# A change to a kernel

A Trainium2 kernel in Tile. Each change is traced through the code before it is run; then its result is given, and at the end why.

## The inputs

From the reference program:

~~~python
kernel_name = 'mk_gnn_preln_d1_gnn_r16_0e191d'
~~~

The reference program's inputs, by name, type and shape:

~~~text
x: float32 [3125, 768]
src: int32 [53125]
dst: int32 [53125]
L0_gnn_W1: float32 [768, 1024]
L0_gnn_a_src1: float32 [4, 256]
L0_gnn_a_dst1: float32 [4, 256]
L0_gnn_b1: float32 [1024]
L0_gnn_g1: float32 [1024]
L0_gnn_be1: float32 [1024]
L0_gnn_Wr1: float32 [768, 1024]
L0_gnn_br1: float32 [1024]
L0_gnn_W2: float32 [1024, 768]
L0_gnn_a_src2: float32 [1, 768]
L0_gnn_a_dst2: float32 [1, 768]
L0_gnn_b2: float32 [768]
L0_gnn_g2: float32 [768]
L0_gnn_be2: float32 [768]
L0_gnn_Wr2: float32 [1024, 768]
L0_gnn_br2: float32 [768]
~~~

## The kernel

This version passes the check below. Parts that the changes do not touch are left out, as marked.

~~~python
from contextlib import ExitStack
from itertools import count
import concourse.bass as bass
import concourse.tile as tile
from concourse import mybir
from concourse.bass import ds
from concourse.masks import make_identity
from concourse._compat import with_exitstack
F32 = mybir.dt.float32
F32R = mybir.dt.float32r
BF16 = mybir.dt.bfloat16
F8 = mybir.dt.float8e4
I32 = mybir.dt.int32
I16 = mybir.dt.int16
AF = mybir.ActivationFunctionType
OP = mybir.AluOpType
AX = mybir.AxisListType
PSUM = bass.MemoryType.PSUM
DRAM = bass.MemoryType.DRAM
DVE = mybir.EngineType.DVE
# ... lines 21 to 26 left out
J = 17
S = J * 128
QUARTERS = [(0,), (0,), (0,), (0,), (0, 1), (1,), (1,), (1,), (1, 2), (2,), (2,), (2,), (2, 3), (3,), (3,), (3,), (3,)]
# ... lines 30 to 33 left out
FROM = [0, 5, 9, 13]
POS = [FROM[j % 4] + j // 4 for j in range(J)]
# ... lines 36 to 61 left out
):
    nc = tc.nc
    N, D = x.shape
    E = src.shape[0]
    H, C1 = a_src1.shape
    HC = H * C1
    C2 = W2.shape[1]
    P = 128
    NB = -(-N // P)
    LAST = N - (NB - 1) * P
    Q = 125
    F = E // Q
    NK1, NK2 = D // 128, HC // 128
    R2 = C2 + 2
# ... lines 76 to 82 stand in the diff
    NG = n_late // 2
    late_in = [late[2 * i:2 * i + 2] for i in range(NG)]
    late_in[-1] += late[2 * NG:]
    WIDE = 2 * P + LAST
    assert late[-1] == NB - 1 and n_late % 2 == 1
    JL = 4 * -(-LAST // 32)
    NQ = 4 * NB
    W = WIN + 64
    EV = -(-E // 32)
    assert F * Q == E and NQ <= 128 and N < CODE - 2 and (NB + 1) * P * CODE < 1 << 24
    def rows_of(b):
        return P if b < NB - 1 else LAST
    def cols_of(i):
        return sum(rows_of(b) for b in late_in[i])
    def tiles_of(b):
        return J if b < NB - 1 else JL
# ... lines 99 to 105 stand in the diff
    h1T_d = dram.tile([NB, 128, NK2, P], F32, name="h1T_d")
    alo1_d = dram.tile([128 * J, 2 * H * NB], F32, name="alo1_d")
    pk_d = dram.tile([EV * 32 + W], I32, name="pk_d")
    views_d = dram.tile([EV, W], I32, name="views_d")
    rel16_d = dram.tile([NB * S], I16, name="rel16_d")
    src16_d = dram.tile([NB * S], I16, name="src16_d")
    slo16_d = dram.tile([NB * S], I16, name="slo16_d")
    keep_d = dram.tile([H * NB, S + 2], BF16, name="keep_d")
    hot_d = dram.tile([NB, 128, WIN], F8, name="hot_d")
    parts_d = dram.tile([2, C2], F32, name="parts_d")
# ... lines 116 to 123 left out
    iota_i = const.tile([128, 128], I32, name="iota_i")
# ... lines 125 to 127 left out
    node_i = const.tile([128, 1], I32, name="node_i")
# ... lines 129 to 134 left out
    idx_s = const.tile([128, NB * J], I32, name="idx_s")
# ... lines 136 to 144 left out
    asad1 = const.tile([P, NB, 2 * H], F32, name="asad1")
# ... lines 146 to 150 left out
        return bass.AP(tensor=vec.tensor, offset=vec.offset, ap=[[0, parts], [1, n]])
# ... lines 152 to 158 left out
    def store_rows(q, dst_, b, t):
        for o, e in pieces(b):
            q.dma_start(dst_[b * P + o:b * P + e, :], t[o:e])
# ... lines 162 to 165 left out
    def split_biases(pool):
# ... lines 167 to 171 left out
        hi = pool.tile([128, C2 // 128], F32R, name="ball_hi")
        nc.vector.tensor_copy(hi, v)
        lo = pool.tile([128, C2 // 128], F32R, name="ball_lo")
        nc.vector.tensor_sub(lo, v, hi.bitcast(F32))
        for i, t in enumerate((hi, lo)):
# ... lines 177 to 181 left out
    def divided(pool, v, shape, name, by=P):
        t = pool.tile(shape, F32, name=name + "t")
        nc.vector.tensor_scalar(t, v, 1.0 / by, -0.5 + 0.5 / by, op0=OP.mult, op1=OP.add)
        ti = pool.tile(shape, I32, name=name + "i")
# ... lines 186 to 190 left out
        nc.vector.tensor_scalar(up, t, float(by), None, op0=OP.is_ge)
# ... lines 192 to 196 left out
    def edge_list(ep, pe):
        d_i = ep.tile([Q, F + 1], I32, name="d_i")
        nc.sync.dma_start(d_i[:, :F], dst.rearrange("(p f) -> p f", f=F))
        nc.sync.dma_start(d_i[:Q - 1, F:], dst.rearrange("(p f) -> p f", f=F)[1:, 0:1])
# ... lines 201 to 207 stand in the diff
        nc.vector.memset(pad, NB * P * CODE)
        nc.sync.dma_start(pk_d[E:], pad)
        yield
        d_f = ep.tile([Q, F + 1], F32, name="d_f")
        nc.vector.tensor_copy(d_f, d_i)
        s_f = ep.tile([Q, F], F32, name="s_f")
# ... lines 214 to 225 stand in the diff
        yield
        cnt = ep.tile([Q, NQ + 3], F32, name="cnt")
        first = ep.tile([Q, 1], I32, name="first")
        nc.vector.tensor_scalar(first, d_i[:, 0:1], 5, None, op0=OP.logical_shift_right)
        mark = ep.tile([Q, 6], F32, name="marks")
        for i in range(3):
            nc.vector.tensor_scalar(mark[:, i:i + 1], first, float(i + 1), None, op0=OP.add)
# ... lines 233 to 239 stand in the diff
        nc.vector.tensor_scalar(cnt[:, :NT], iota_f[:Q, :NT], mark[:, 2:3], float(F), op0=OP.is_ge, op1=OP.mult)
        part = ep.tile([Q, NT], F32, name="part")
        for i in range(2):
            nc.vector.tensor_scalar(part, iota_f[:Q, :NT], mark[:, i:i + 1], below[:, i:i + 1],
                                    op0=OP.is_equal, op1=OP.mult)
# ... lines 245 to 251 stand in the diff
        nc.vector.scalar_tensor_tensor(cnt[:, NT + 1:], below[:, 0:1], 2.0, cnt[:, NT + 1:], op0=OP.mult, op1=OP.add)
        ones = ep.tile([Q, 1], F32, name="ones")
        nc.vector.memset(ones, 1.0)
# ... lines 255 to 286 left out
        nc.vector.tensor_reduce(flag_f, bad, axis=AX.X, op=OP.max)
        nc.vector.tensor_copy(flag, flag_f)
        at = ep.tile([1, NQ], I32, name="at")
        nc.vector.tensor_scalar(at, over, 0.0, float(E - 1), op0=OP.max, op1=OP.min)
        low = ep.tile([1, NQ], I32, name="low")
        nc.vector.tensor_scalar(low, at, 31, None, op0=OP.bitwise_and)
        two = ep.tile([1, 2, NQ], F32, name="two")
        nc.vector.tensor_copy(two[:, 1], low)
        nc.vector.tensor_scalar(at, at, 5, None, op0=OP.logical_shift_right)
# ... lines 296 to 302 left out
    def windows(pe):
        with tc.tile_pool(name="cw", bufs=1, side="right", reuse_waits="tile") as ep:
            n = NQ
            w = ep.tile([n, W], I32, name="w_in")
            nc.gpsimd.indirect_dma_start(
                out=w, out_offset=None, in_=views_d[:, :],
                in_offset=bass.IndirectOffsetOnAxis(ap=view[:n, 0:1], axis=0))
# ... lines 310 to 314 left out
            q_i = ep.tile([128, 1], I32, name="q_i")
# ... lines 316 to 320 left out
            nc.vector.scalar_tensor_tensor(back[:n], back[:n], 32.0 * CODE, ahead_s[:n], op0=OP.mult, op1=OP.subtract)
            tails = ep.tile([n, P], I32, name="tails")
            nc.vector.memset(tails, 0)
            yield
            a = ep.tile([n, W], I32, name="w_a")
            m = ep.tile([n, W], I32, name="w_m")
            nc.vector.tensor_scalar(a, w, base[:n], None, op0=OP.subtract)
# ... lines 328 to 333 left out
            t = ep.tile([n, W + 32], I32, name="w_t")
            nc.vector.memset(t[:, W:], 0)
            yield
            s = 1
            while s <= 32:
                nc.vector.tensor_scalar(m, w, s * CODE, None, op0=OP.bitwise_and)
                nc.vector.scalar_tensor_tensor(t[:, :W], m, 0.0, w, op0=OP.is_gt, op1=OP.mult)
                nc.vector.tensor_sub(a, w, t[:, :W])
                nc.vector.tensor_add(w, a, t[:, s:s + W])
                if s in (2, 8):
                    yield
                s *= 2
            v = w[:, :WIN]
            nc.vector.tensor_scalar(a[:, :WIN], v, 0.0, back[:n], op0=OP.is_gt, op1=OP.mult)
            nc.vector.tensor_add(v, v, a[:, :WIN])
            nc.sync.dma_start(tails[1:], w[:n - 1, 512:WIN])
# ... lines 350 to 353 left out
            nc.vector.tensor_scalar(m[:, :WIN], m[:, :WIN], 1.0, 0.0, op0=OP.subtract, op1=OP.max)
# ... lines 355 to 358 left out
            nc.vector.tensor_scalar(r16[:, 0], m[:, :WIN], 1.0, None, op0=OP.subtract)
# ... lines 360 to 363 left out
        with tc.tile_pool(name="wn", bufs=1, side="right", reuse_waits="tile") as ep:
# ... lines 365 to 368 left out
            for _ in range(4):
                yield
            for t, to in ((k16, rel_s), (s16, idx_s)):
# ... lines 372 to 374 left out
                pt = pe.tile([128, 512], F32, name="pe")
# ... lines 376 to 379 left out
                nc.vector.tensor_copy(to.rearrange("p (b j) -> p j b", j=J),
                                      pt[:, :J * NB].rearrange("p (j b) -> p j b", b=NB))
            hi_i = ep.tile([128, NB * J], I32, name="hi_i")
            nc.vector.tensor_scalar(hi_i, idx_s, P.bit_length() - 1, None, op0=OP.logical_shift_right)
            for o, e, j in CLASSES:
                nc.vector.tensor_copy(hi_s.rearrange("p (b j) -> p b j", j=J)[:, :, o:e],
                                      hi_i.rearrange("p (b j) -> p b j", j=J)[:, :, j::4])
# ... lines 387 to 392 left out
    def last_slots(pool, upto):
        nc.vector.tensor_scalar(upto, upto, -1.0, 0.0, op0=OP.add, op1=OP.max)
        nc.vector.tensor_scalar(upto, upto, float(S - 1), None, op0=OP.min)
        yield
        j, p = divided(pool, upto, [128, NB], "ul", 128)
        yield
        nc.vector.scalar_tensor_tensor(p, p, float(J), j, op0=OP.mult, op1=OP.add)
        q, r = divided(pool, j, [128, NB], "um", 4)
        yield
        nc.vector.scalar_tensor_tensor(p, q, -3.0, p, op0=OP.mult, op1=OP.add)
        nc.vector.scalar_tensor_tensor(q, r, 3.0, p, op0=OP.mult, op1=OP.add)
        nc.vector.tensor_scalar(r, r, 1.0, None, op0=OP.min)
# ... lines 405 to 420 stand in the diff
    def norm_steps(pool, z, n, apart=1):
        f = n // 2
        P = z.shape[0]
# ... lines 424 to 428 left out
        for _ in range(apart):
# ... lines 430 to 432 left out
        for _ in range(apart // 2 + 1):
# ... lines 434 to 451 left out
    def one_hot(pool, list_, n, name, bufs=3):
# ... lines 453 to 459 left out
    def own_products(heads, pp, oh, tabd_b, bufs=1):
        n = 6 * heads
        pd = pp.tile([128, 512], F32, name="pd", bufs=bufs)[:, :J * n]
        for c in range(WIN // 128):
            o = FROM[c % 4] + c // 4
            nc.tensor.matmul(pd[:, o * n:(o + 4) * n], oh[:, c * 128:(c + 1) * 128],
                             tabd_b.rearrange("p q t v -> p (q t v)"), start=(c == 0), stop=True,
                             skip_group_check=True)
# ... lines 468 to 486 left out
    def rows_and_slots(heads, pp, tag, bufs):
        R, G = heads * NB, group_of(heads)
# ... lines 489 to 507 left out
    def weights(heads, own, al, alo, keep, sr, xs, pp, nq, fill, steps):
        R = heads * NB
# ... lines 510 to 527 left out
        for _ in to_rows(al, xs):
# ... lines 529 to 537 left out
        for _ in to_slots(bw, lambda js, p: nc.vector.tensor_max(m[:, js], p, a_s[:, js])):
# ... lines 539 to 548 left out
        for i, _ in enumerate(to_rows(al, xs)):
# ... lines 550 to 553 left out
        for i, _ in enumerate(to_slots(xs, lambda js, p: nc.scalar.activation(alo[:, js, heads:, :], p, AF.Copy))):
# ... lines 555 to 557 left out
    def sums(heads, cols, table, al, alo_d, ahead, lag, gp, ap, pp, end, more, pace, first=None, delay=0.0):
# ... lines 559 to 591 left out
        def ask(b):
            ao = asked[b] = ap.tile([128, 2 * heads, NB], F32, name="ao", bufs=3)
            nc.gpsimd.indirect_dma_start(
                out=ao.rearrange("p v b -> p (v b)"), out_offset=None, in_=alo_d[:, :],
                in_offset=bass.IndirectOffsetOnAxis(ap=at_last[:, b:b + 1], axis=0))
        turns = count()
        owns = {}
        def fetch(b, k):
            got = {}
            for j in ROUNDS[k]:
# ... lines 602 to 604 left out
                nc.gpsimd.indirect_dma_start(
                    out=g, out_offset=None, in_=table[:, :],
                    in_offset=bass.IndirectOffsetOnAxis(ap=idx_s[:, b * J + j:b * J + j + 1], axis=0))
# ... lines 608 to 617 left out
        def weights_of(b, j):
            c = b * J + j
            lo, hi = 32 * QUARTERS[j][0], 32 * QUARTERS[j][-1] + 32
# ... lines 621 to 626 left out
        with tc.manual_schedule(engines={PE, ACT, DVE}):
            ready = fetch(0, 0)
            for b in range(NB):
                pa = pp.tile([P, 2, 512], F32, name="pa", bufs=2)
                opened = set()
                last_q = (rows_of(b) - 1) // 32
                for k, js in enumerate(ROUNDS):
# ... lines 634 to 638 left out
                    for o in range(0, width, n):
                        for q, w, g in made:
                            to = (o // f, q)
                            nc.tensor.matmul(pa[32 * q:32 * q + 32, o // f, o % f:o % f + n], w[:, o // cols, :],
                                             g[:, o:o + n], start=to not in opened, stop=False,
                                             skip_group_check=True)
                            opened.add(to)
# ... lines 646 to 650 left out
                running.append(finish(b, owns.pop(b), pa))
            k = 0
            while running:
# ... lines 654 to 660 stand in the diff
        g1_c = mp.tile([128, NK2], F32, name="g1_c")
        be1_c = mp.tile([128, NK2], F32, name="be1_c")
        keep1 = mp.tile([H * NB, S + 2], BF16, name="keep1")
        with tc.tile_pool(name="h0", bufs=1) as hp, tc.tile_pool(name="pm1", bufs=1, space=PSUM) as pm1, \
                ExitStack() as right, tc.manual_schedule(engines={PE}):
            w1 = mp.tile([128, NK1, W1C], F32, tag="W", name="w1")
            ring = mp.tile([128, NK1 * HC // D, D], F32, tag="B", name="ring")
            AHEAD = NK1 * HC // D
            h0, groups, later_in = {}, [], {}
            so = right.enter_context(tc.tile_pool(name="so1", bufs=1, side="right"))
# ... lines 671 to 678 stand in the diff
                def fetch(b):
                    load_rows(nc.sync, ring[:, b % AHEAD], x, b)
                found = {}
                def stats(b):
                    P = rows_of(b)
# ... lines 684 to 692 left out
                def normal(b):
                    P = rows_of(b)
                    xt = ring[:P, b % AHEAD]
                    mv, sd = found.pop(b)
                    rstd = dp.tile([P, 1], F32, name="bn_rs", bufs=4)
                    nc.vector.reciprocal(rstd, sd)
                    nc.vector.tensor_scalar(xt, xt, mv[:, 0:1], rstd, op0=OP.subtract, op1=OP.mult)
                def flip(b):
                    r = rows_of(b)
                    if b in late:
# ... lines 703 to 709 stand in the diff
                        if i % GB == 0:
                            groups.append(hp.tile([128, NK1, GB * P], F32, name=f"h0g{i // GB}"))
                        h0[b] = groups[-1][:, :, i % GB * P:i % GB * P + P]
                    xt = ring[:r, b % AHEAD]
                    for k0 in range(0, NK1, 3):
                        pt = pp.tile([128, 4, 128], F32, name="pt", bufs=3)
                        for k in range(3):
                            nc.tensor.transpose(pt[:, k, :r], xt[:, (k0 + k) * 128:(k0 + k + 1) * 128],
                                                ident[:r, :r])
                        nc.scalar.activation(h0[b][:, k0:k0 + 3, :], pt[:, :3, :r], AF.Relu)
                    if b + AHEAD < NB:
                        fetch(b + AHEAD)
                    for i in range(NG):
# ... lines 723 to 771 stand in the diff
                        for i, a in enumerate((a_src2, a_dst2)):
                            nc.sync.dma_start(ab2[:, i, :], bcast(a, C2, 128))
                        w2k = {}
                        def get(k):
                            if k < NK2:
                                w2k[k] = fp.tile([128, C2], F32, name="w2k")
                                nc.sync.dma_start(w2k[k], W2[k * 128:(k + 1) * 128, :])
                        get(0)
                        get(1)
                        yield
                        for k in range(NK2):
# ... lines 783 to 786 left out
                            get(k + 2)
                            if k % 2:
                                yield
                def own_lookups():
                    with tc.tile_pool(name="sd1", bufs=1, side="right", reuse_waits="tile") as sb:
# ... lines 792 to 795 left out
                        def table(b0, b1):
                            n = b1 - b0
                            part = parts_of(sb, asad1[:, b0:b1].rearrange("p b v -> p (b v)"), n * 2 * H, "own%d" % b0)
                            t = sb.tile([P, n, 4, 3, 2 * H], BF16, name="tabd%d" % b0)
                            v = lambda i: part[:, i, :].rearrange("p (b v) -> p b v", v=2 * H)
                            by_quarter(t, v, n, H)
                            for i in range(3):
                                nc.vector.tensor_copy(tabs[:, i, :, b0:b1], v(i)[:, :, :H].rearrange("p b h -> p h b"))
                            for b in range(b0, b1):
                                tabd[b] = t[:, b - b0]
                        cuts = [0, 5, 10, 15, 20, NB]
                        upto = dict(zip(cuts[:-1], cuts[1:]))
                        for b in range(NB + 1):
                            if b < NB:
                                ohs[b] = one_hot(sb, ds_.pop(b), WIN, "ohd")
                                if b + 3 < NB:
                                    ds_[b + 3] = window(sb, b + 3)
                                hot = sb.tile([128, WIN], F8, name="hot", bufs=3)
                                nc.scalar.activation(hot, ohs[b], AF.Copy, accum_out=cnt[:, b:b + 1], saturate=False)
                                nc.sync.dma_start(hot_d[b], hot)
                            if b in upto:
                                assert known >= upto[b]
                                table(b, upto[b])
# ... lines 819 to 825 stand in the diff
                listed = False
                def beside():
                    nonlocal listed
                    with tc.tile_pool(name="fa", bufs=1, side="right", reuse_waits="tile") as ap:
                        abs1 = folded(ap, H, C1, a_src1, a_dst1, nc.sync)
                        yield
                        yield from fold(abs1, w1, NK1, H, C1, w1[:, :, HC:])
                    with tc.tile_pool(name="el", bufs=1, side="right", reuse_waits="tile") as ep:
                        yield from edge_list(ep, pp)
                    yield from windows(pp)
                    listed = True
                    yield from fold_w2()
                    yield from own_lookups()
                work = beside()
                quota = {-2: 1, -1: 0, 0: 1, 1: 2, 2: 2}
                pace = {0: 0, 1: 2, 2: 4, 3: 4, 4: 3}
                LEAD = 3
                for b in range(2):
                    fetch(b)
                for b in range(-1 - LEAD, NB):
                    if b == -1 - LEAD:
                        nc.vector.memset(w1[:, :, 0:HC:C], 0.0)
# ... lines 848 to 853 stand in the diff
                    if b > 3 and b + LEAD + 1 < NB:
                        stats(b + LEAD + 1)
                    if 0 <= b + LEAD < NB:
                        normal(b + LEAD)
                    if b >= 0:
                        flip(b)
                    if b <= 3 and b + LEAD + 1 < NB:
                        stats(b + LEAD + 1)
                    n = quota.get(b, 1 if b > 0 else 0)
                    some(work, n - n // 2)
                    if b > 3:
                        while known < min(b, 2 * (b - 3)):
                            next(narrow_)
                    some(wide_, pace.get(b, 3 if 8 < b < 13 else 2 if b in (6, 15) else 1) if b > 0 else 0)
                    some(work, n // 2)
                some(narrow_, 1)
                some(narrow_, 1)
                assert known == NB
                while not listed:
                    some(wide_, 1)
                    some(work, 1)
                wr1 = mp.tile([128, NK1, HC], F32, tag="B", name="wr1")
                for k in range(NK1):
                    nc.sync.dma_start(wr1[:, k, :], Wr1[k * 128:(k + 1) * 128, :])
                def early():
                    for gi in range(EARLY):
                        for m in range(NK2):
                            if m % 2 == 0:
                                rt = hp.tile([128, GB, 2, P], F32, name="rt", bufs=2)
                            pm = pm1.tile([128, 512], F32, name="pm", bufs=3)
                            for k in range(NK1):
                                nc.tensor.matmul(pm, wr1[:, k, m * 128:(m + 1) * 128], groups[gi][:, k, :],
                                                 start=(k == 0), stop=(k == NK1 - 1))
                                if k == NK1 - 1:
                                    nc.scalar.activation(rt[:, :, m % 2, :], pm.rearrange("p (b n) -> p b n", n=P),
# ... lines 889 to 892 left out
                                yield
                fill = early()
                split_biases(mp)
# ... lines 896 to 907 stand in the diff
            with tc.tile_pool(name="pq1", bufs=1, space=PSUM) as pp, tc.manual_schedule(engines={ACT, DVE}):
                with tc.tile_pool(name="sb1", bufs=1) as sb:
                    n = J * H * NB
                    pick = scr[:, :n].rearrange("p (j h b) -> p j h b", h=H, b=NB)
                    def ends_of_lists():
                        of_i = sb.tile([128, 128], I32, name="of_i")
# ... lines 914 to 919 left out
                        same = sb.tile([128, 128], F32, name="same")
# ... lines 921 to 927 left out
                        held_p = pp.tile([128, 512], F32, name="pq", bufs=4)
                        nc.tensor.matmul(held_p[:NB, :4], cnt, mine_f, start=True, stop=True)
                        held = sb.tile([NB, 4], F32, name="held")
                        nc.vector.tensor_copy(held, held_p[:NB, :4])
                        yield
                        begin = sb.tile([NB, 4], F32, name="begin")
                        nc.vector.memset(begin, 0.0)
                        for q in range(3):
                            nc.vector.tensor_add(begin[:, q + 1:q + 2], begin[:, q:q + 1], held[:, q:q + 1])
                            nc.vector.tensor_scalar(begin[:, q + 1:q + 2], begin[:, q + 1:q + 2], 512.0 * (q + 1), None,
                                                    op0=OP.max)
                        yield
                        begin_p = pp.tile([128, 512], F32, name="pq", bufs=4)
                        nc.tensor.transpose(begin_p[:4, :NB], begin, ident[:NB, :NB])
# ... lines 942 to 947 left out
                        upto_p = pp.tile([128, 512], F32, name="pq", bufs=4)
                        nc.tensor.matmul(upto_p[:, :NB], tri, cnt, start=True, stop=False)
                        nc.tensor.matmul(upto_p[:, :NB], spot, turned, start=False, stop=True)
                        upto = sb.tile([128, NB], F32, name="upto")
                        nc.vector.tensor_copy(upto, upto_p[:, :NB])
                        yield
                        yield from last_slots(sb, upto)
                    nc.sync.dma_start(keep1, keep_d)
# ... lines 956 to 963 stand in the diff
                        ohh = sb.tile([128, J, NB], BF16, name="ohh", bufs=3)
                        nc.vector.tensor_tensor(
                            ohh, iota_f[:, None, :NB].to_broadcast([128, J, NB]),
# ... lines 967 to 974 stand in the diff
                    weights(H, own, al1, alo1, keep1, sr, xs1, pp, 4, fill, (8, 20, 6))
                for _ in fill:
                    pass
        with tc.tile_pool(name="w2", bufs=1, reuse_waits="tile") as wp, tc.tile_pool(name="e1", bufs=2, reuse_waits="tile") as ep, \
                tc.tile_pool(name="a1", bufs=1, reuse_waits="tile") as ap, \
                tc.tile_pool(name="g1", bufs=1, reuse_waits="tile") as gp, tc.tile_pool(name="pg1", bufs=1, space=PSUM) as pp:
            loaded, made, whole, gone = {}, {}, set(), set()
            def load(i, k, q=nc.sync):
                if i < NG:
                    n = cols_of(i)
                    t = loaded[i, k] = wp.tile([128, WIDE], F32, name="h0k", bufs=11)
                    q.dma_start(t[:, :n], h0T_d[i][:, k, :n])
            for k in range(NK1):
                load(0, k, nc.scalar)
            b1_b = wp.tile([P, HC], F32, name="b1_b")
            nc.sync.dma_start(b1_b, bcast(b1, HC))
            def later():
                for i, members in enumerate(late_in):
                    n = cols_of(i)
                    held = [b for g in late_in[:i] for b in g]
                    while len([b for b in held if b not in gone]) + len(members) > 4:
# ... lines 996 to 998 left out
                    for m in range(NK2):
                        pm = pp.tile([128, 512], F32, name="pr", bufs=2)
# ... lines 1001 to 1016 left out
            def first():
# ... lines 1018 to 1026 left out
            def end1(b, z, share):
# ... lines 1028 to 1035 left out
                for h in range(H):
                    cs = slice(h * C1, (h + 1) * C1)
# ... lines 1038 to 1044 left out
                def flip(k0):
                    pt = pp.tile([128, 512], F32, name="p2", bufs=2).rearrange("p (k n) -> p k n", n=128)
# ... lines 1047 to 1061 left out
                row = ep.tile([P, RW], F32, name="row2")[:r]
# ... lines 1063 to 1078 left out
    with tc.tile_pool(name="m2", bufs=1, reuse_waits="tile") as mp, \
            tc.tile_pool(name="pg2", bufs=1, space=PSUM, reuse_waits="tile") as pp:
# ... lines 1081 to 1084 left out
        def small(shape, name, dt=F32, bufs=1):
            return mp.tile(shape, dt, name=name, bufs=bufs)
# ... lines 1087 to 1090 left out
        slots = [small([128, J, 32], f"slots{i}") for i in range(2)]
# ... lines 1092 to 1141 left out
        def residuals():
            for i, b in enumerate(makes):
# ... lines 1144 to 1158 left out
                for c, pm in enumerate(pms):
                    cs = slice(c * f, (c + 1) * f)
                    nc.vector.tensor_add(xr[:r, cs], pm[:, :f], xr[:r, cs])
                whole.add(b)
        fill = residuals()
# ... lines 1164 to 1168 left out
        line = [(p, k, j) for p, b in enumerate(order) for k, js in enumerate(ROUNDS) for j in js if j < tiles_of(b)]
        asked = freed = 0
        def fetch():
            nonlocal asked
            while asked < min(len(line), freed + RING):
                p, _, j = line[asked]
# ... lines 1175 to 1177 left out
                nc.gpsimd.indirect_dma_start(
                    out=g, out_offset=None, in_=table2[:, :],
                    in_offset=bass.IndirectOffsetOnAxis(ap=idx_s[:, c:c + 1], axis=0))
# ... lines 1181 to 1198 left out
        def softmax(p):
            nonlocal w0, v0, top0
            b = order[p]
            at, e = slots[p % 2], pens.pop(p)
# ... lines 1203 to 1252 left out
        def finish(p):
# ... lines 1254 to 1257 left out
            for i in range(2):
                cs = slice(i * f, (i + 1) * f)
# ... lines 1260 to 1335 left out
):
    nc = tc.nc
    N, D = x.shape
    E = src.shape[0]
    H, C1 = a_src1.shape
    HC = H * C1
    C2 = W2.shape[1]
    P = 125
    NB = N // P
    NT = E // P
# ... lines 1346 to 1350 left out
    NK1, NK2 = D // 128, HC // 128
    NI = NB * KB
    assert NI % P == 0
    NIK = NI // P
    const = ctx.enter_context(tc.tile_pool(name="const", bufs=1))
    state = ctx.enter_context(tc.tile_pool(name="state", bufs=1))
    dram = ctx.enter_context(tc.tile_pool(name="dram", bufs=1, space=DRAM))
    table1 = dram.tile([N, R1], F32, name="table1")
# ... lines 1359 to 1381 left out
        return bass.AP(tensor=vec.tensor, offset=vec.offset, ap=[[0, parts], [1, n]])
    def rows(t, b):
        return t[b * P:(b + 1) * P, :]
    def edges_prologue():
        with tc.tile_pool(name="ep", bufs=1) as ep, tc.tile_pool(name="epp", bufs=1, space=PSUM) as epp:
            mnmx = ep.tile([CR, 2, TB], F32, name="mnmx")
            for name, v, all_ in (("d", dst, dst_all), ("s", src, src_all)):
# ... lines 1389 to 1392 left out
                pt = epp.tile([P, NT], F32, name="pt" + name)
# ... lines 1394 to 1420 left out
            t2 = ep.tile([NB, NT], F32, name="t2")
# ... lines 1422 to 1425 left out
            lo = ep.tile([NB, 2], F32, name="lo")
# ... lines 1427 to 1459 left out
            first = ep.tile([P, 1, NB], F32, name="first")
# ... lines 1461 to 1472 left out
    def fold(pool, tmp, tags, w, nk, heads, cols, a_s, a_d, name):
        wa = pool.tile([128, nk, 2 * heads], F32, name=name)
        for m, a in ((0, a_s), (1, a_d)):
            ab = tmp.tile([128, heads * cols], F32, name=name + "b", tag=tags[0])
# ... lines 1477 to 1506 left out
        row = acc[:, b * R1:b * R1 + R]
# ... lines 1508 to 1534 left out
    def attend(heads, cols, R, table):
# ... lines 1536 to 1542 left out
        with tc.tile_pool(name="gp", bufs=1) as gp, tc.tile_pool(name="lw", bufs=2) as lw, \
                tc.tile_pool(name="lp", bufs=1, space=PSUM) as lp:
# ... lines 1545 to 1637 left out
    with tc.tile_pool(name="w1", bufs=1) as wp, tc.tile_pool(name="d1", bufs=2) as dp:
        w1 = wp.tile([128, NK1, HC], F32, name="w1")
# ... lines 1640 to 1643 left out
        with tc.tile_pool(name="wr1", bufs=1) as wrp, tc.tile_pool(name="pd1", bufs=1, space=PSUM) as pp:
# ... lines 1645 to 1662 left out
    with tc.tile_pool(name="wr2", bufs=1) as wp, tc.tile_pool(name="d2", bufs=2) as dp, \
            tc.tile_pool(name="pd2", bufs=1, space=PSUM) as pp:
# ... lines 1665 to 1693 left out
    with tc.tile_pool(name="v3", bufs=1) as wp, tc.tile_pool(name="d3", bufs=3) as dp:
# ... lines 1695 to 1739 left out
~~~

## The check

Each version is built for the chip and then run in the instruction-level simulator with its race detector on. The run must end, and the outputs must be finite and agree with the reference within bounds. A version can fail by a data race, a semaphore race, a deadlock, NaN or inf, wrong values, a read of memory that it has not written, or a refusal by the build. The simulator fills memory that was never written with NaN and refuses most reads of bytes that still belong to an earlier tile. Tile gives a tile its slot at its first write; tiles of one tag take their slots in the order in which the code first writes them, while other ready work may be reordered; a deadlock over slots is found when the kernel is built.

## Change 1, to the kernel above

~~~diff
--- before.py
+++ after.py
@@ -76,7 +76,6 @@
     RW = C2 + 16
     GB = 4
     EARLY = 3
-    ASKED = 12
     n_late = NB - EARLY * GB
     late = [b for b in range(NB) if (b + 1) * n_late // NB > b * n_late // NB]
     soon = [b for b in range(NB) if b not in late]
@@ -99,7 +98,6 @@
     const = ctx.enter_context(tc.tile_pool(name="const", bufs=1))
     dram = ctx.enter_context(tc.tile_pool(name="dram", bufs=1, space=DRAM))
     table1 = dram.tile([N, HC], F32, name="table1")
-    as_d = dram.tile([NB * P, H], F32, name="as_d")
     table2 = dram.tile([N, RW], F32, name="table2")
     h0T_d = dram.tile([NG, 128, NK1, WIDE], F32, name="h0T_d")
     r1T_d = dram.tile([NB, 128, NK2, P], F32, name="r1T_d")
@@ -201,7 +199,7 @@
         end = ep.tile([1, 1], I32, name="end")
         nc.vector.memset(end, -1)
         nc.sync.dma_start(d_i[Q - 1:, F:], end)
-        s_i = ep.tile([Q, F], I32, name="s_i")
+        s_i = ep.tile([Q, F], I32, tag="s_i", name="s_i")
         nc.sync.dma_start(s_i, src.rearrange("(p f) -> p f", f=F))
         tail = EV * 32 + W - E
         pad = ep.tile([1, tail], I32, name="pad")
@@ -214,12 +212,12 @@
         nc.vector.tensor_copy(s_f, s_i)
         own = ep.tile([Q, F], F32, name="own")
         nc.vector.tensor_tensor(own, d_f[:, :F], s_f, OP.is_equal)
-        end_ = ep.tile([Q, F], F32, name="end_")
+        end_ = ep.tile([Q, F], F32, tag="end_", name="end_")
         nc.vector.tensor_tensor(end_, d_f[:, :F], d_f[:, 1:], OP.not_equal)
         nc.vector.tensor_tensor(own, own, end_, OP.mult)
         nc.vector.tensor_scalar(s_f, s_f, 1.0, None, op0=OP.add)
         nc.vector.scalar_tensor_tensor(s_f, own, float(CODE - 1), s_f, op0=OP.mult, op1=OP.max)
-        pk = ep.tile([Q, F], I32, name="pk")
+        pk = ep.tile([Q, F], I32, tag="s_i", name="pk")
         nc.vector.scalar_tensor_tensor(pk, d_f[:, :F], float(CODE), s_f, op0=OP.mult, op1=OP.add)
         nc.sync.dma_start(pk_d[:E].rearrange("(p f) -> p f", f=F), pk)
         nc.gpsimd.dma_start(views_d, bass.AP(tensor=pk_d.tensor, offset=pk_d.offset, ap=[[32, EV], [1, W]]))
@@ -233,7 +231,7 @@
         below = ep.tile([Q, 2], F32, name="below")
         nc.vector.tensor_scalar(mark[:, 3:6], mark[:, 0:3], 32.0, None, op0=OP.mult)
         for i in range(2):
-            less = ep.tile([Q, F], BF16, name="less", bufs=2)
+            less = ep.tile([Q, F], BF16, name="less")
             nc.vector.tensor_scalar(less, d_f[:, :F], mark[:, 3 + i:4 + i], 0.0, op0=OP.is_lt, op1=OP.add,
                                     accum_out=below[:, i:i + 1])
         NT = NQ + 1
@@ -245,7 +243,7 @@
             nc.vector.tensor_add(cnt[:, :NT], cnt[:, :NT], part)
         yield
         nc.vector.tensor_reduce(cnt[:, NT:NT + 1], own, axis=AX.X, op=OP.add)
-        down = ep.tile([Q, F], F32, name="down")
+        down = ep.tile([Q, F], F32, tag="end_", name="down")
         nc.vector.tensor_tensor(down, d_f[:, :F], d_f[:, 1:], OP.is_gt)
         nc.vector.tensor_reduce(cnt[:, NT + 1:], down, axis=AX.X, op=OP.add)
         nc.vector.tensor_tensor(below[:, 0:1], d_f[:, F - 1:F], mark[:, 5:6], OP.is_ge)
@@ -405,16 +403,17 @@
         nc.vector.tensor_add(q, q, r)
         nc.vector.tensor_copy(at_last, q)
     def folded(tmp, heads, cols, a_s, a_d, q):
-        t = tmp.tile([128, 4, heads * cols], F32, name="ab")
+        t = tmp.tile([128, 2, heads * cols], F32, name="ab")
+        junk = tmp.tile([128, 2, cols], F32, name="junk")
         for i, a in enumerate((a_s, a_d)):
             q.dma_start(t[:, i, :], bcast(a, heads * cols, 128))
-        return [t[:, i, :] for i in range(4)]
+        return [t[:, 0, :], t[:, 1, :], junk[:, 0], junk[:, 1]]
     def fold(abs_, w, nk, heads, cols, to):
         for h in range(heads):
             cs = slice(h * cols, (h + 1) * cols)
             for k in range(nk):
                 for m in range(2):
-                    nc.vector.scalar_tensor_tensor(abs_[2 + m][:, cs], w[:, k, cs], 1.0, abs_[m][:, cs],
+                    nc.vector.scalar_tensor_tensor(abs_[2 + m], w[:, k, cs], 1.0, abs_[m][:, cs],
                                                    op0=OP.mult, op1=OP.mult,
                                                    accum_out=to[:, k, m * heads + h:m * heads + h + 1])
             yield
@@ -654,7 +653,6 @@
                 step(k)
                 k = (k + 1) % len(ROUNDS)
     with tc.tile_pool(name="m1", bufs=1) as mp:
-        al1 = mp.tile([128, J, H, NB], F32, name="al1")
         wa2 = mp.tile([128, NK2, 2], F32, name="wa2s")
         W1C = HC + 2 * H
         br1_c = by_chunk(br1, mp, NK2, "br1_c")
@@ -671,8 +669,6 @@
             own = so.tile([128, J, 2 * H, NB], F32, name="own")
             tabs = so.tile([P, 3, H, NB], BF16, name="tabs")
             cnt = so.tile([128, NB], F32, name="cnt")
-            alp = so.tile([128, ASKED, J, H], F32, name="alp")
-            nc.gpsimd.memset(alp[:, ASKED - 1], 0.0)
             with tc.tile_pool(name="w1", bufs=1) as wp, tc.tile_pool(name="d1", bufs=2) as dp, \
                     tc.tile_pool(name="pd1", bufs=1, space=PSUM) as pp, \
                     tc.manual_schedule(engines={ACT, DVE}):
@@ -703,7 +699,7 @@
                         i = min(late.index(b) // 2, NG - 1)
                         o = P * late_in[i].index(b)
                         if o == 0:
-                            later_in[i] = wp.tile([128, NK1, cols_of(i)], F32, name=f"h0l{i}")
+                            later_in[i] = wp.tile([128, NK1, WIDE], F32, name="h0l", bufs=3)[:, :, :cols_of(i)]
                         h0[b] = later_in[i][:, :, o:o + r]
                     else:
                         i = soon.index(b)
@@ -723,49 +719,100 @@
                         if b == late_in[i][-1]:
                             nc.scalar.dma_start(h0T_d[i][:, :, :cols_of(i)], later_in[i])
                 C = (HC - P) // 2
-                PARTS = [(0, C), (C, 2 * C), (2 * C, W1C)]
                 rows1 = {}
                 known = 0
-                def product(b, i):
-                    nonlocal known
+                PAIRS = [(b, b + 1) for b in range(2, NB - 2, 2)]
+                T1, T2, T3, T4 = combined = [
+                    wp.tile([128, 3, C], F32, name="t1"), wp.tile([128, 3, C], F32, name="t2"),
+                    mp.tile([128, 3, C], F32, tag="AL", name="t3"), wp.tile([128, 3, C], F32, name="t4")]
+                B11, B12, B21, B22 = [w1[:, k:k + 3, o:o + C] for k in (0, 3) for o in (0, C)]
+                def combine():
+                    nc.gpsimd.tensor_tensor(T1, B12, B11, OP.subtract)
+                    nc.gpsimd.tensor_tensor(T2, B22, T1, OP.subtract)
+                    nc.gpsimd.tensor_tensor(T3, B22, B12, OP.subtract)
+                    nc.gpsimd.tensor_tensor(T4, B21, T2, OP.subtract)
+                sides = {}
+                def side(b, c):
+                    s_ = sides[b] = wp.tile([128, 4, 3, P], F32, name="side", bufs=2)
+                    lo, hi = [[h0[t][:, k:k + 3, :] for t in (b, c)] for k in (0, 3)]
+                    nc.gpsimd.tensor_tensor(s_[:, 0], lo[1], hi[1], OP.add)
+                    nc.gpsimd.tensor_tensor(s_[:, 1], s_[:, 0], lo[0], OP.subtract)
+                    nc.gpsimd.tensor_tensor(s_[:, 2], lo[0], lo[1], OP.subtract)
+                    nc.gpsimd.tensor_tensor(s_[:, 3], hi[0], s_[:, 1], OP.subtract)
+                def new_row(b):
+                    rows1[b] = wp.tile([P, 2 * C], F32, name="row", bufs=3)[:rows_of(b)]
+                    return rows1[b]
+                def alone(b):
                     r = rows_of(b)
-                    o, e = PARTS[i]
-                    if i == 0:
-                        rows1[b] = wp.tile([P, 2 * C], F32, name="row", bufs=3)[:r]
-                    row = rows1[b] if i < 2 else wp.tile([P, P], F32, name="row_s", bufs=3)[:r]
-                    pm = pm1.tile([128, 512], F32, name="pm", bufs=3)
-                    for k in range(NK1):
-                        nc.tensor.matmul(pm[:r, :e - o], h0[b][:, k, :], w1[:, k, o:e],
-                                         start=(k == 0), stop=(k == NK1 - 1))
-                        if k == 2 and i < 2:
-                            yield
-                    if i < 2:
-                        nc.scalar.activation(row[:, o:e], pm[:r, :C], AF.Copy)
+                    row = new_row(b)
+                    for i in range(2):
+                        o = i * C
+                        pm = pm1.tile([128, 512], F32, name="pm", bufs=3)
+                        for k in range(NK1):
+                            nc.tensor.matmul(pm[:r, :C], h0[b][:, k, :], w1[:, k, o:o + C],
+                                             start=(k == 0), stop=(k == NK1 - 1))
+                            if k == 2:
+                                yield
+                        nc.scalar.activation(row[:, o:o + C], pm[:r, :C], AF.Copy)
                         if i:
                             store_rows(nc.scalar, table1[:, :2 * C], b, rows1.pop(b))
-                    else:
-                        nc.scalar.activation(asad1[:r, b, :], pm[:r, P:e - o], AF.Copy)
+                        yield
+                def pair(b, c):
+                    if b not in sides:
+                        side(b, c)
+                    s_ = sides.pop(b)
+                    rc, rb = new_row(c), new_row(b)
+                    first, second = slice(0, C), slice(C, 2 * C)
+                    X, Y, Z = [pm1.tile([128, 512], F32, name="pm", bufs=3)[:, :C] for _ in range(3)]
+                    def go(to, left, right, begin=False):
+                        for k in range(3):
+                            nc.tensor.matmul(to, left[:, k, :], right[:, k, :], start=begin and k == 0, stop=True,
+                                             skip_group_check=True)
+                    go(X, h0[b][:, :3], B11, True)
+                    nc.scalar.activation(rc[:, first], X, AF.Copy)
+                    yield
+                    go(Y, s_[:, 1], T2, True)
+                    nc.vector.tensor_add(rb[:, second], Y, rc[:, first])
+                    yield
+                    go(X, h0[b][:, 3:], B21)
+                    nc.scalar.activation(rb[:, first], X, AF.Copy)
+                    yield
+                    go(Y, s_[:, 2], T3)
+                    nc.vector.tensor_add(rc[:, second], Y, rc[:, first])
+                    if b + 2 < NB - 2 and c + 2 in h0:
+                        side(b + 2, c + 2)
+                    yield
+                    go(Z, s_[:, 0], T1, True)
+                    nc.vector.tensor_add(rc[:, second], Z, rc[:, second])
+                    yield
+                    go(Y, h0[c][:, 3:], T4)
+                    nc.vector.tensor_add(rc[:, first], Y, rc[:, first])
+                    store_rows(nc.scalar, table1[:, :2 * C], c, rows1.pop(c))
+                    yield
+                    go(Z, s_[:, 3], B22)
+                    nc.vector.tensor_add(rb[:, second], Z, rb[:, second])
+                    store_rows(nc.scalar, table1[:, :2 * C], b, rows1.pop(b))
+                    yield
+                def wide():
+                    yield from alone(0)
+                    yield from alone(1)
+                    for b, c in PAIRS:
+                        yield from pair(b, c)
+                    yield from alone(NB - 1)
+                def narrow():
+                    nonlocal known
+                    for b in range(NB):
+                        r = rows_of(b)
+                        row = wp.tile([P, P], F32, name="row_s", bufs=3)[:r]
+                        pm = pp.tile([128, 4, 128], F32, name="pt", bufs=3).rearrange("p k n -> p (k n)")
+                        for k in range(NK1):
+                            nc.tensor.matmul(pm[:r, :W1C - 2 * C], h0[b][:, k, :], w1[:, k, 2 * C:],
+                                             start=(k == 0), stop=(k == NK1 - 1))
+                        nc.scalar.activation(asad1[:r, b, :], pm[:r, P:W1C - 2 * C], AF.Copy)
                         nc.scalar.activation(row, pm[:r, :P], AF.Copy)
                         known = b + 1
                         store_rows(nc.scalar, table1[:, 2 * C:], b, row)
-                        if b % 5 == 4:
-                            at = as_d.rearrange("(b p) h -> p b h", p=P)
-                            nc.scalar.dma_start(at[:, b - 4:b + 1], asad1[:, b - 4:b + 1, :H])
-                    yield
-                def wide():
-                    for b in range(NB):
-                        for i in range(2):
-                            yield from product(b, i)
-                def narrow():
-                    for b in range(NB):
-                        yield from product(b, 2)
-                def asks():
-                    for b in range(NB - ASKED, NB):
-                        for j in range(tiles_of(b)):
-                            nc.gpsimd.indirect_dma_start(
-                                out=alp[:, b - (NB - ASKED), POS[j], :], out_offset=None, in_=as_d[:, :],
-                                in_offset=bass.IndirectOffsetOnAxis(ap=idx_s[:, b * J + j:b * J + j + 1], axis=0))
-                            yield
+                        yield
                 def fold_w2():
                     with tc.tile_pool(name="wf", bufs=2, side="right", reuse_waits="tile") as fp:
                         ab2 = fp.tile([128, 2, C2], F32, name="ab2", bufs=1)
@@ -819,7 +866,7 @@
                             if b:
                                 own_values(own, b - 1, own_products(H, pp, ohs.pop(b - 1), tabd[b - 1]))
                             yield
-                wide_, narrow_, asks_ = wide(), narrow(), asks()
+                wide_, narrow_ = wide(), narrow()
                 def some(steps, n):
                     for _ in range(n):
                         next(steps, None)
@@ -848,6 +895,7 @@
                         for cs in (slice(0, C), slice(C, 2 * C), slice(2 * C, HC)):
                             for k in range(NK1):
                                 nc.gpsimd.dma_start(w1[:, k, cs], W1[k * 128:(k + 1) * 128, cs])
+                        combine()
                     if b == -LEAD:
                         for i in range(2, AHEAD):
                             fetch(i)
@@ -896,12 +944,9 @@
                 for _ in wide_:
                     some(wide_, 1)
                     some(work, 1)
-                    some(asks_, 3)
                 for _ in work:
                     some(fill, 3)
-                    some(asks_, 2)
-                for _ in asks_:
-                    pass
+            al1 = mp.tile([128, J, H, NB], F32, tag="AL", name="al1")
             scr = mp.tile([128, S + J * 2 * H * NB], F32, tag="W", name="scr")
             xs1 = scr[:H * NB, :S]
             alo1 = scr[:, S:].rearrange("p (j v b) -> p j v b", j=J, b=NB)
@@ -956,8 +1001,8 @@
                     by_chunk(g1, None, NK2, g1_c)
                     by_chunk(be1, None, NK2, be1_c)
                     slots = ends_of_lists()
-                    for b in range(NB - ASKED):
-                        some(fill, 7)
+                    for b in range(NB):
+                        some(fill, 4 + b % 2)
                         t = sb.tile([128, S], I16, name="s", bufs=2)
                         nc.sync.dma_start(t, slo16_d[b * S:(b + 1) * S][None, :].to_broadcast([128, S]))
                         ohs = one_hot(sb, t, S, "ohs")
@@ -967,8 +1012,6 @@
                             hi_s[:, b * J:(b + 1) * J, None].to_broadcast([128, J, NB]), OP.is_equal)
                         source_values(H, al1, b, pp, 4, group_of(H), ohs, tabs, ohh, pick)
                         next(slots, None)
-                    for b in range(NB - ASKED, NB):
-                        nc.vector.tensor_copy(al1[:, :, :, b], alp[:, b - (NB - ASKED)])
                     for _ in slots:
                         pass
                 with tc.tile_pool(name="sr1", bufs=1) as sr:
~~~

### Trace

1. Hunks in order.
   - `ASKED` and the DRAM tile `as_d` are deleted.
   - In `edge_list`, `pk` shares tag `s_i`, `down` shares tag `end_`, and `less` loses one buffer.
   - `folded` keeps two wide tiles plus a small `junk`; `fold` writes its product to all of `abs_[2 + m]`.
   - `al1` leaves the head of `m1` and is made later under tag `"AL"`, which `t3` holds first.
   - `alp` and its memset are deleted.
   - `later_in[i]` changes from one tag per group (`h0l{i}`) to the single tag `h0l` with `bufs=3`, shape `[128, NK1, WIDE]`.
   - `product` and `asks` are replaced by `combine`, `side`, `alone`, `pair`, `wide` and `narrow`; `narrow` takes its PSUM from tag `pt`.
   - `combine()` follows the W1 loads, the `asks_` calls go, and the `ohs` loop covers all NB blocks.

2. Sizes. The old store under `if b % 5 == 4` had to cover all blocks, `cuts` passes 20, `NQ <= 128` gives NB at most 32, and `n_late % 2 == 1` with `n_late = NB - 12` makes NB odd. So NB = 25, n_late = 13, NG = 6. `late` is the set of b where floor(13(b+1)/25) steps up: 1, 3, 5, ..., 21, 23, 24. `late_in` is [1,3], [5,7], [9,11], [13,15], [17,19], [21,23,24]. `soon` is the even blocks 0 to 22. WIDE covers the widest (last) group, so the slices are in bounds.

3. Is the seven-product algebra right? Call A11, A12 the low and high k halves of block b, and A21, A22 those of block c. `side` gives S1 = A21+A22, S2 = S1-A11, S3 = A11-A21, S4 = A12-S2. `combine` gives T1 = B12-B11, T2 = B22-T1, T3 = B22-B12, T4 = B21-T2. X ends as A11·B11 + A12·B21, the first half of row b. Y takes S2T2, then S3T3, then A22T4; Z takes S1T1, then S4B22. `rc[second]` is P1+P6+P7+P5, `rc[first]` is P1+P6+P7+A22T4, and `rb[second]` is P1+P6+P5+P3. These are Winograd's combinations with T4's sign turned. `range(2, NB - 2, 2)` gives pairs (2,3) to (22,23); 0, 1 and 24 go alone. Values agree.

4. Does accumulation across steps keep its partial sums? X, Y, Z are each `[128, 512]` F32, one 2 KiB bank, and only the first matmul of each passes `start`. The Trainium skill's PSUM page says such a matmul clears bits over its own bank and written quadrants, so the three groups are independent.

5. Engine legality. The GpSimd `tensor_tensor` operands are all SBUF (`w1`, `h0`, `wp` and `mp` tiles). The DVE adds take one PSUM and one SBUF input. These are allowed.

6. `al1` and `t3`: the last `t3` reader is `go(Y, s_[:, 2], T3)` in the last pair. `for _ in wide_` exhausts `wide` before `al1` is made. That reuse closes. `pk` is written after `tensor_copy(s_f, s_i)`, and `down` after `own` consumed `end_`; any later use in left-out lines 255 to 286 cannot be seen.

7. Can tag `h0l` with three slots be served? Groups 0, 1, 2 fill it. Group 3 is first written by `flip(13)` and needs group 0 released; group 4 by `flip(17)` needs group 1; group 5 by `flip(21)` needs group 2, blocks 9 and 11. A release depends on every accessor of the tile, including those the code issues later. So the step count of `wide_` matters.

8. Steps of `wide`: `alone(0)` yields 4 times (1-4), `alone(1)` 5-8, then each pair yields 7 times: (2,3) is 9-15, (4,5) 16-22, (6,7) 23-29, (8,9) 30-36, (10,11) 37-43.
   The call is `some(wide_, pace.get(b, 3 if 8 < b < 13 else 2 if b in (6, 15) else 1) if b > 0 else 0)`, after `flip(b)`. Running totals at the end of each b: 1:2, 2:6, 3:10, 4:13, 5:14, 6:16, 7:17, 8:18, 9:21, 10:24, 11:27, 12:30, 13:31, 14:32, 15:34, 16:35, 17:36, 18:37, 19:38, 20:39, 21:40, 22:41, 23:42, 24:43.
   No other printed line advances `wide_` before the loop ends.

9. Group 0's last wide use is in pair (2,3), over by step 15; 30 steps are out before `flip(13)`. Group 1's last is in pair (6,7), over by step 29; 35 are out before `flip(17)`. `narrow` stays about one block behind. Both reuses are served.

10. Group 2: `go(Y, h0[c][:, 3:], T4)` with c = 11 is the sixth piece of pair (10,11), step 42. It is issued in trip b = 23. `flip(21)` comes after only 39 steps. So ACT's `nc.scalar.activation(h0[b][:, k0:k0 + 3, :], ...)` for b = 21 needs a slot still held for a PE matmul issued two trips later.

11. Could that matmul be moved ahead to free the slot? The block lies inside `tc.manual_schedule(engines={PE})`, with `tc.manual_schedule(engines={ACT, DVE})` nested in it, which reads as keeping the written order on PE, ACT and DVE. On PE, ahead of step 42, stands `narrow` for block 21: at b = 22, `while known < min(b, 2 * (b - 3))` reaches known = 22. Its matmul reads `h0[21]`, which is what ACT cannot write. The `pt` tag also jams: `flip(21)` takes two of its three slots, `narrow(20)` the third, and `flip(22)` needs more, while their evacuations queue on ACT behind the stuck activation. The cycle is: ACT write of `h0[21]` → slot of group 2 → PE step 42 → PE `narrow(21)` → ACT write of `h0[21]`. If the nested schedule lifted PE's order, the matmul could move up; the printed lines do not suggest that.

12. Remaining rings, briefly. `row` has 3 slots: a pair holds two, and the next pair's `rb` waits on the previous `rc` store, already issued. `side` has two slots and at most two live. `h0[7]` exists at step 19 (b = 9), so early `side` is guarded by `c + 2 in h0`. SBUF gains, among others, `t1`, `t2`, `t4`, `junk` and two `side` slots, but loses part of `h0l`, `alp` and half of `ab`; the full total cannot be formed.

13. Weighing: algebra, PSUM use and the tag reuse in `edge_list` and `"AL"` hold on the printed lines. The three-slot `h0l` ring does not match the unchanged `pace`: group 5 asks for group 2's slot three wide steps before its last reader is issued. With engine order fixed this is a certain cycle, met while the kernel is scheduled. The forecast is a deadlock over slots; the doubt is how the nested manual schedules treat PE.

Verdict before the run: it deadlocks (chance of passing: 19 in 100).

### Result

The version deadlocked.

~~~text
DeadlockException: Deadlock detected!
Tile wr1_1559 (needed by I-1560, InstDMACopy from kernel.py::925) is waiting for a slot of tag 'B' of pool 'm1' (bufs=1); all of that tag's slots are held by ring_133.
Tile side_1585 (needed by I-1586, InstTensorTensor from kernel.py::738) is waiting for a slot of tag 'side' (without tag= or offset=, a tile's tag is its name) of pool 'w1' (bufs=2); all of that tag's slots are held by side_1160, side_1408.
Tile h0l_1379 (needed by I-1384, InstActivation from kernel.py::715) is waiting for a slot of tag 'h0l' (without tag= or offset=, a tile's tag is its name) of pool 'w1' (bufs=3); all of that tag's slots are held by h0l_1031, h0l_1218, h0l_791.
Tile pt_1413 (needed by I-1414, InstMatmult from kernel.py::713) is waiting for a slot of tag 'pt' (without tag= or offset=, a tile's tag is its name) of pool 'pd1' (bufs=3); all of that tag's slots are held by pt_1380, pt_1385, pt_1394.
If the tiles on a line above must be live at the same time, raise bufs= for their tag or give some of them another tag.
  line 1778, in kernel: with _tile.TileContext(nc) as tc:
~~~

## Trying a fix

Steps 10 and 11 found it: `h0l_1379`, needed by I-1384, is group 5, and the three held slots are groups 2 to 4. The waits on `pt`, `side` and `B` follow. It is enough that step 42 precede `flip(21)`; pacing supplies that without a fourth wide buffer.

~~~diff
--- before.py
+++ after.py
@@ -913,5 +913,5 @@
                         while known < min(b, 2 * (b - 3)):
                             next(narrow_)
-                    some(wide_, pace.get(b, 3 if 8 < b < 13 else 2 if b in (6, 15) else 1) if b > 0 else 0)
+                    some(wide_, pace.get(b, 3 if 8 < b < 13 else 2 if b == 6 or 14 < b < 20 else 1) if b > 0 else 0)
                     some(work, n // 2)
                 some(narrow_, 1)
~~~

The totals become 34, 36, 38, 40 and 42 for b from 15 to 19, so group 2's last reader stands two trips before `flip(21)`. Groups 0 and 1 stay served, and every pair starts after its blocks exist. No tile grows. The remaining risk is a fault behind the deadlock: a later slot wait, or wrong values in a left-out consumer. The count itself is firm. Chance of passing: 83 in 100.

The patched version passed the check.

The run confirms that moving four wide steps into trips 16 to 19 cures the fault; the patched version was not run on a chip. It keeps the three-slot ring and gives up only the old spacing of those steps. "The waits on `pt`, `side` and `B` follow" is partly false: the `pt` wait also closes the cycle. The transposes of `flip(22)` stand on PE ahead of step 42, and they wait for `pt` slots whose readers on ACT are the stuck activation and the work behind it.

## Why change 1 failed

A tile's slot is free only after its last accessor, so that accessor may not stand, in kept engine order, behind the write that waits for the slot or behind work that itself waits for that write. The slot rule comes from the check's text and step 7, the kept order from the `manual_schedule` lines. Before the change each late group had its own tag, `h0l{i}`, so a late reader in the slow `pace` delayed no other group.

On a chip. The build stops while the instructions are being ordered, so no program exists and nothing reaches a chip.

The trace in hindsight. Steps 7 to 11 decided it: the running totals 39 before `flip(21)` and 42 for the last reader recount correctly. The deadlock bears out the reading of the nested `manual_schedule` that steps 11 and 13 left in doubt, though no printed line states it: the PE work was not lifted past the stuck transposes. Step 6 left lines 255 to 286 open, and step 12 the space total; neither decided the result, and the pass of the patched version shows no fault there. The trace named no second fault, and the run showed none.

To carry over. When several per-group tiles are folded into one tag with fewer slots and the engines keep written order, count the paced steps issued before each new group's first write. Compare that with the step holding the last reader of the group whose slot it takes.
